# A change to a kernel

A Trainium2 kernel in Tile. Each change is traced through the code before it is run; then its result is given, and at the end why.

## The inputs

From the reference program:

~~~python
kernel_name = 'mk_gnn_resnorm_d1_gnn_r8_e7dcf2'
_drawn_inputs = setup_inputs
def setup_inputs(seed: int=0):
    np.random.seed(seed)
    _w = jnp.asarray
    def _rec_inputs():
        import jax
        import jax.numpy as jnp
        _gk = jax.random.key(seed)
        x = -0.0008691 + 1 * jax.random.normal(jax.random.fold_in(_gk, 1), (12500, 128), jnp.float32)
        src = jax.random.randint(jax.random.fold_in(_gk, 2), (400000,), 0, 12500, jnp.int32)
        dst = jax.random.randint(jax.random.fold_in(_gk, 3), (400000,), 0, 12500, jnp.int32)
        _o = jnp.argsort(dst, stable=True)
        src = src[_o]
        dst = dst[_o]
        edge_type_2 = jax.random.randint(jax.random.fold_in(_gk, 12), (400000,), 0, 2, jnp.int32)
        return (x, src, dst, edge_type_2)
    x, src, dst, edge_type_2 = _rec_inputs()
    def _L0_gnn_setup():
        import jax, jax.numpy as jnp
        import numpy as np
        IN_DIM = 128
        OUT_DIM = 128
        N_NODES = 1250
        N_EDGES = 80000
        key = jax.random.key(seed)
        ks = jax.random.split(key, 9)
        X = jax.random.normal(ks[0], (N_NODES, IN_DIM), dtype=jnp.float32)
        edge_index = jax.random.randint(ks[1], (2, N_EDGES), 0, N_NODES, dtype=jnp.int64)
        edge_types = jax.random.randint(ks[2], (N_EDGES,), 0, 2, dtype=jnp.int64)
        s = 1.0 / np.sqrt(IN_DIM)
        W_data = jax.random.uniform(ks[3], (OUT_DIM, IN_DIM), minval=-s, maxval=s, dtype=jnp.float32)
        b_data = jax.random.uniform(ks[4], (OUT_DIM,), minval=-s, maxval=s, dtype=jnp.float32)
        W_control = jax.random.uniform(ks[5], (OUT_DIM, IN_DIM), minval=-s, maxval=s, dtype=jnp.float32)
        b_control = jax.random.uniform(ks[6], (OUT_DIM,), minval=-s, maxval=s, dtype=jnp.float32)
        W_self = jax.random.uniform(ks[7], (OUT_DIM, IN_DIM), minval=-s, maxval=s, dtype=jnp.float32)
        b_self = jax.random.uniform(ks[8], (OUT_DIM,), minval=-s, maxval=s, dtype=jnp.float32)
        return {'X': X, 'edge_index': edge_index, 'edge_types': edge_types, 'W_data': W_data, 'b_data': b_data, 'W_control': W_control, 'b_control': b_control, 'W_self': W_self, 'b_self': b_self}
    _L0_gnn_all = _L0_gnn_setup()
    _L0_gnn_in = {k: v for k, v in _L0_gnn_all.items() if k in ('W_data', 'b_data', 'W_control', 'b_control', 'W_self', 'b_self')}
    del _L0_gnn_all
    return {'x': x, 'src': src, 'dst': dst, 'edge_type_2': edge_type_2, 'L0_gnn_W_data': _L0_gnn_in['W_data'], 'L0_gnn_b_data': _L0_gnn_in['b_data'], 'L0_gnn_W_control': _L0_gnn_in['W_control'], 'L0_gnn_b_control': _L0_gnn_in['b_control'], 'L0_gnn_W_self': _L0_gnn_in['W_self'], 'L0_gnn_b_self': _L0_gnn_in['b_self']}
def setup_inputs(seed=0):
    import zlib
    import numpy as np
    out = dict(_drawn_inputs(seed))
    spreads = {}
    factors = {'L0_gnn_b_self': 3.344}
    for name, (base, spread) in spreads.items():
        noise = np.random.default_rng([zlib.crc32(name.encode()), seed]).standard_normal(out[name].shape)
        drawn = base * np.exp(spread * noise) if base else spread * noise
        out[name] = jnp.asarray(drawn.astype(out[name].dtype))
    for name, factor in factors.items():
        out[name] = (out[name] * factor).astype(out[name].dtype)
    return out
~~~

## The kernel

This version passes the check below. Parts that the changes do not touch are left out, as marked.

~~~python
from contextlib import ExitStack
import concourse.bass as bass
import concourse.tile as tile
from concourse import mybir
from concourse._compat import with_exitstack
from concourse.masks import make_identity
FP = mybir.dt.float32
BF = mybir.dt.bfloat16
I32 = mybir.dt.int32
AF = mybir.ActivationFunctionType
OP = mybir.AluOpType
AX = mybir.AxisListType
PSUM = bass.MemoryType.PSUM
DRAM = bass.MemoryType.DRAM
P = 128
D = 128
N = 12500
E = 400000
NC = E // P
GC = 125
NG = NC // GC
GN = P * GC * N // E
PB = 5
PL = 25
EC = 20
CQ = EC // 4
NE = 5
NWIN = 2 * NE
LAG = 2
DPC = P * N // E
PAD = 10
PW = DPC + 2 * PAD
EW = 88
AW = PW + DPC * (PL - 1)
WMAX = max(AW, EW)
M0 = 50
R = 640
CAP = 32
NBLK = -(-N // P)
NQ = 25
NCELL = 4 * NQ
OVF = 64
TOP = 7
HOLD = 18
AHEAD = 14
ACC_ROWS = 99 * P
EPS = 1e-5
# ... lines 48 to 63 left out
):
    nc = tc.nc
    const = ctx.enter_context(tc.tile_pool(name="const", bufs=1))
    ident = const.tile([P, P], FP, name="ident")
    make_identity(nc, ident)
    eps = const.tile([P, 1], FP, name="eps")
    nc.vector.memset(eps, EPS)
    wT = const.tile([P, 3, D], FP, name="wT")
    brow = const.tile([1, 3, D], FP, name="brow")
    bad = const.tile([1, 1], I32, name="bad")
# ... lines 74 to 80 left out
def finish_rows(nc, fp, h, rows, k, eps, dest):
    st = fp.tile([P, 2, 6], FP, name="st")
    mv = fp.tile([P, 2, 2], FP, name="mv")
# ... lines 84 to 86 left out
    sd = fp.tile([P, 2], FP, name="sd")
    nc.scalar.activation(sd[:rows, :k], mv[:rows, :k, 1], AF.Sqrt, bias=eps[:rows])
    rs = fp.tile([P, 2], FP, name="rs")
    nc.vector.reciprocal(rs[:rows, :k], sd[:rows, :k])
    nm = fp.tile([P, 2], FP, name="nm")
    nc.vector.scalar_tensor_tensor(nm[:rows, :k], mv[:rows, :k, 0], -1.0, rs[:rows, :k], op0=OP.mult, op1=OP.mult)
    o = fp.tile([P, 2, D], FP, name="o")
# ... lines 94 to 98 left out
def merged(*streams):
    for _, _, u in sorted(((at, k, u) for k, us in enumerate(streams) for at, u in us), key=lambda t: t[:2]):
        u()
def evenly(units, a=0.0, b=1.0):
    return [(a + (b - a) * (k + 0.5) / len(units), u) for k, u in enumerate(units)]
def short_path(ctx, tc, const, ident, eps, wT, brow, bad, x, src, dst, etype, ws, bs, out):
    nc = tc.nc
    keep = ctx.enter_context(tc.tile_pool(name="keep", bufs=1))
    dram = ctx.enter_context(tc.tile_pool(name="dram", bufs=1, space=DRAM))
    scr = ctx.enter_context(tc.tile_pool(name="scr", bufs=3, space=DRAM))
    ld = ctx.enter_context(tc.tile_pool(name="ld", bufs=2))
    pre = ctx.enter_context(tc.tile_pool(name="pre", bufs=2))
    big = ctx.enter_context(tc.tile_pool(name="big", bufs=1))
    two = ctx.enter_context(tc.tile_pool(name="two", bufs=2))
    ps1 = ctx.enter_context(tc.tile_pool(name="ps1", bufs=1, space=PSUM))
    ps2 = ctx.enter_context(tc.tile_pool(name="ps2", bufs=3, space=PSUM))
    psg = ctx.enter_context(tc.tile_pool(name="psg", bufs=2, space=PSUM))
    def side():
        return ps1.tile([P, 512], FP, name="side")
    def windows(g):
        c = g * GC
        for i in range(NE):
            yield "p", i, c, PB
            yield "e", i, c + PB, EC
            c += PB + EC
    def of_p(g, i):
        return PL if g % 2 and i == NE - 1 else PB
    def edges(a, c, n):
        return a[c * P:(c + n) * P].rearrange("(p c) -> p c", c=n)
# ... lines 128 to 132 left out
    def load(g, kind):
        names = ("src", "dst", "typ")
        if kind == "e":
            raw[kind, g] = [ld.tile([P, NE, EC], I32, name=f"e{name}") for name in names]
# ... lines 137 to 141 left out
        else:
            raw[kind, g] = [ld.tile([rows_p, P], I32, name=f"p{name}") for name in names]
# ... lines 144 to 150 left out
    first_i = {k: keep.tile([1, NG, NE], I32, name=f"first_{k}") for k in "ep"}
    def load_first(kind):
        for k, i, c, _ in windows(0):
            if k == kind:
                nc.sync.dma_start(
                    out=first_i[k][:, :, i:i + 1],
                    in_=dst.rearrange("(o g e) -> o g e", o=1, g=NG)[:, :, c * P:c * P + 1],
                )
# ... lines 159 to 161 left out
    near_i = keep.tile([rows_p, NG], I32, name="near_i")
    for kind, i, c, _ in windows(0):
# ... lines 164 to 172 left out
    x3 = keep.tile([P, NBLK, 3, D], BF, name="x3")
    rows3 = dram.tile([N, 3 * D], BF, name="rows3")
    step = 14
    def split_x(pool):
        tiles, units = {}, []
        pieces = [(b, min(step, NBLK - b), P) for b in range(0, NBLK, step)]
        b, m, _ = pieces.pop()
        pieces += [(b, m - 1, P), (b + m - 1, 1, N - (NBLK - 1) * P)]
        def at(t, b, m, rows):
            return t[b * P:b * P + (m - 1) * P + rows, :].rearrange("(k p) d -> p k d", p=rows)
        def fetch(b, m, rows):
            t = tiles[b] = pool.tile([P, step, D], FP, name="xt")[:rows, :m, :]
            nc.scalar.dma_start(out=t, in_=at(x, b, m, rows))
        def split(b, m, rows):
            t = tiles.pop(b)
            h, mm, lo = (x3[:rows, b:b + m, j, :] for j in range(3))
            nc.scalar.copy(h, t)
            nc.vector.tensor_sub(t, t, h)
            nc.scalar.copy(mm, t)
            parted.append(nc.vector.tensor_sub(lo, t, mm))
        def store():
            for b, m, rows in pieces:
                nc.sync.dma_start(
                    out=at(rows3, b, m, rows), in_=x3[:rows, b:b + m].rearrange("p k j d -> p k (j d)")
                )
# ... lines 198 to 201 left out
            def unit(k=k, p=p):
                split(*p)
                if k + ahead < len(pieces):
                    fetch(*pieces[k + ahead])
            units.append(unit)
        return units, store
    split_units, store_rows = split_x(pro.enter_context(tc.tile_pool(name="pro", bufs=4)))
    tmp = early.enter_context(tc.tile_pool(name="tmp", bufs=1))
    wn = tmp.tile([P, 3, D], FP, name="wn")
    bias = keep.tile([P, 2, D], BF, name="bias")
# ... lines 212 to 215 left out
    def iota(shape, pattern, base, mult, name):
        t = tmp.tile([P] + shape, I32, name=name)
        nc.gpsimd.iota(t, pattern=pattern, base=base, channel_multiplier=mult)
        return t
    def table(n, base, name):
        t = keep.tile([P, n], BF, name=name)
        nc.vector.tensor_copy(t, iota([n], [[1, n]], base, 0, f"{name}_i"))
        return t
    cell_col = keep.tile([P, NCELL], BF, name="cell_col")
# ... lines 225 to 230 left out
    ident_b = keep.tile([P, P], BF, name="ident_b")
    nc.vector.tensor_copy(ident_b, ident)
    lane_f = keep.tile([P, 1], FP, name="lane_f")
    nc.vector.tensor_copy(lane_f, iota([1], [[0, 1]], 0, 1, "i3"))
    zero = keep.tile([P, 1], FP, name="zero")
    nc.vector.memset(zero, 0.0)
    start1 = keep.tile([P, 1], FP, name="start1")
# ... lines 238 to 240 left out
    left = keep.tile([P, 1], FP, name="left")
# ... lines 242 to 246 left out
    blks = [keep.tile([P, NE, 2 * EC], BF, name=f"blk{k}") for k in range(3)]
    for t in blks:
        nc.vector.memset(t, -1.0)
    slot_col = keep.tile([P, TOP, OVF], BF, name="slot_col")
    nc.vector.tensor_copy(slot_col, iota([TOP, OVF], [[-1, TOP], [1, OVF]], 0, 0, "i5"))
    om_all = keep.tile([P, TOP + 1, OVF], BF, name="om_all")
    nc.vector.memset(om_all, 0.0)
    ltri = keep.tile([P, 4, P], BF, name="ltri")
    free, own = iota([4, P], [[P // 4, 4], [1, P]], 0, 0, "i6"), iota([4], [[P // 4, 4]], 0, 1, "i7")
    own_f = tmp.tile([P, 4], FP, name="own_f")
# ... lines 257 to 259 left out
    for a in range(4):
        nc.vector.tensor_scalar(ltri[:, a, :], free[:, a, :], own_f[:, a:a + 1], None, op0=OP.is_gt)
    one_col = keep.tile([P, P], BF, name="one_col")
    nc.vector.memset(one_col, 0.0)
    nc.vector.memset(one_col[:, 0:6], 1.0)
    scale = tmp.tile([1, 2, P], BF, name="scale")
    nc.vector.memset(scale[:, 0, :], 128.0)
    nc.vector.memset(scale[:, 1, :], 1.0)
    worst = keep.tile([P, 3, P], FP, name="worst")
    nc.vector.memset(worst, 0.0)
    over_n = keep.tile([P, len(each_e)], BF, name="over_n")
    halves = tmp.tile([1, 2, NG * NE], I32, name="halves")
# ... lines 272 to 275 left out
    halves_b = tmp.tile([1, 2, NG * NE], BF, name="halves_b")
    nc.vector.tensor_copy(halves_b, halves)
    fin0 = side()
    for i in range(2):
        nc.tensor.matmul(fin0[:, :NG * NE], scale[:, i, :], halves_b[:, i, :], start=(i == 0), stop=(i == 1))
    node0 = keep.tile([P, NG, NE], FP, name="node0")
    nc.vector.tensor_copy(node0, fin0[:, :NG * NE].rearrange("p (g w) -> p g w", w=NE))
    def places_after(ins):
        with tc.issue_after(ins.ins):
            places_and_weights()
    def places_and_weights():
        near = raw["near"] = keep.tile([rows_p, NG], FP, name="near")
        from_i = tmp.tile([rows_p, 1], I32, name="from_i")
        from_f = tmp.tile([rows_p, 1], FP, name="from_f")
        nc.gpsimd.iota(from_i, pattern=[[0, 1]], base=-PAD, channel_multiplier=DPC)
        nc.vector.tensor_copy(from_f, from_i)
        for k in range(1, NE):
            ge = raw[f"ge{k}"] = tmp.tile([rows_p, 1], FP, name=f"ge{k}")
            nc.vector.tensor_scalar(
                ge, from_f, float(DPC * PB * k - PAD), float(-DPC * PB), op0=OP.is_ge, op1=OP.mult
            )
        for k in range(1, NE):
            nc.vector.tensor_add(from_f, from_f, raw.pop(f"ge{k}"))
        nc.vector.tensor_scalar(near, near_i, from_f, None, op0=OP.add)
        place = tmp.tile([1, 2, NG, NWIN], FP, name="place")
        ref = tmp.tile([1, NG, NE, 2], I32, name="ref")
        nc.gpsimd.iota(ref, pattern=[[GN, NG], [0, NE], [-PAD, 2]], base=PAD - M0, channel_multiplier=0)
        ref = ref.rearrange("o g e k -> o g (e k)")
        least = tmp.tile([1, NG, NWIN], FP, name="least")
        for i, (_, _, c, _) in enumerate(windows(0)):
            nc.vector.memset(least[:, :, i:i + 1], float(max(0, c * DPC - PAD)))
        for at, k in enumerate("pe"):
                each = place[:, 0].rearrange("o g (i k) -> o g i k", k=2)[:, :, :, at]
                nc.vector.tensor_tensor(
                    each, first_i[k], ref.rearrange("o g (i k) -> o g i k", k=2)[:, :, :, at], op=OP.subtract
                )
        nc.vector.tensor_tensor(place[:, 1], place[:, 0], least, op=OP.max)
        nc.vector.tensor_scalar(place[:, 1], place[:, 1], float(R - WMAX), None, op0=OP.min)
        place_i = raw["place"] = keep.tile([1, NG, NWIN], I32, name="place_i")
        nc.vector.tensor_copy(place_i, place[:, 1])
        nc.vector.tensor_tensor(place[:, 0], place[:, 0], place[:, 1], op=OP.not_equal)
        nc.vector.tensor_reduce(worst[0:1, 2, 0:1], place[:, 0].rearrange("o g w -> o (g w)"), AX.X, OP.max)
        wps = side()
        for i in range(3):
            nc.tensor.transpose(wps[:, i * D:(i + 1) * D], wn[:, i, :], ident)
        nc.scalar.copy(wT, wps[:, :3 * D].rearrange("p (i d) -> p i d", d=D))
    b_parts = dram.tile([3, 3, D], BF, name="b_parts")
    def bparts():
        part = tmp.tile([1, 3, 3, D], BF, name="part")
        rest = tmp.tile([1, 3, D], FP, name="rest")
        nc.vector.tensor_copy(part[:, 0], brow)
        nc.vector.tensor_tensor(rest, brow, part[:, 0], op=OP.subtract)
        nc.vector.tensor_copy(part[:, 1], rest)
        nc.vector.tensor_tensor(part[:, 2], rest, part[:, 1], op=OP.subtract)
        nc.sync.dma_start(
            out=b_parts.rearrange("j i d -> (j i d)").rearrange("(o e) -> o e", o=1),
            in_=part.rearrange("o j i d -> o (j i d)"),
        )
    def bias_rows():
        for at in [at + k for at in range(0, P, CAP) for k in (0, 3)]:
            nc.sync.dma_start(out=bias[at:at + 3, :, :], in_=b_parts[:, 0:2, :])
        nc.sync.dma_start(out=bias[6:9, 0, :], in_=b_parts[:, 2, :])
    codes = {}
    def code_of(rel, typ, width, k, kind):
        rows, n = rel.shape
        w = worst[:rows, k, :n]
        nc.vector.scalar_tensor_tensor(w, rel, float(1 - width), w, op0=OP.add, op1=OP.max)
        nc.vector.scalar_tensor_tensor(w, rel, -1.0, w, op0=OP.mult, op1=OP.max)
        second = pre.tile([rows, n], FP, name=f"{kind}sec")
        nc.vector.tensor_scalar(second, typ, 0.0, float(width), op0=OP.not_equal, op1=OP.mult)
        code = pre.tile([rows, n], FP, name=f"{kind}code")
        nc.vector.scalar_tensor_tensor(code, rel, 1.0 if kind == "e" else 0.0, second, op0=OP.add, op1=OP.add)
        return code
    def twice(name, t):
        t2 = pre.tile(list(t.shape) + [2], BF, name=name, bufs=3)
        nc.scalar.copy(t2, t.rearrange("p (n o) -> p n o", o=1).to_broadcast(list(t2.shape)))
        return t2
    def prep_p(g):
        s, d, t = raw.pop(("p", g))
        n = rows_p
        sf = pre.tile([n, P], FP, name="psf")
        rel = pre.tile([n, P], FP, name="prel")
        def first():
            nc.vector.tensor_copy(sf, s)
            nc.vector.tensor_scalar(rel, d, raw["near"][:, g:g + 1], None, op0=OP.subtract)
            codes["n", g] = code_of(rel, t, PW, 0, "p")
        def then():
            ps = side()
            nc.tensor.transpose(ps[:, :n], sf, ident[:n, :n])
            nc.tensor.transpose(ps[:, 128:128 + n], codes.pop(("n", g)), ident[:n, :n])
            idx = pre.tile([P, n], I32, name="pidx", bufs=3)
            nc.scalar.copy(idx, ps[:, :n])
            codes["p", g] = (idx, twice("pcol2", ps[:, 128:128 + n]))
        return [first, then]
    def prep_e(g):
        s, d, t = (a.rearrange("p i c -> p (i c)") for a in raw.pop(("e", g)))
        n = NE * EC
        rel = pre.tile([P, n], FP, name="erel")
        shape = [P, NE, EC]
        nc.vector.tensor_tensor(
            rel.rearrange("p (i c) -> p i c", c=EC), d.rearrange("p (i c) -> p i c", c=EC),
            node0[:, g].rearrange("p (i o) -> p i o", o=1).to_broadcast(shape), op=OP.subtract,
        )
        code = code_of(rel, t, EW, 1, "e")
        parts = pre.tile([P, 2, n], I32, name="parts")
# ... lines 381 to 384 left out
        pk = pre.tile([P, n], FP, name="pk")
        nc.vector.scalar_tensor_tensor(pk, s, 256.0, code, op0=OP.mult, op1=OP.add)
        vals2 = pre.tile([P, n, 2, 2], BF, name="vals2", bufs=3)
# ... lines 388 to 390 left out
    slots = {}
    def select(sel, col, code2):
        rows, n, width = sel.shape
        shape = [rows, n, width // 2, 2]
        nc.vector.tensor_tensor(
            sel.rearrange("p n (w t) -> p n w t", t=2),
            col[:rows].rearrange("p (o w t) -> p o w t", o=1, t=2).to_broadcast(shape),
            code2.rearrange("p n (o t) -> p n o t", o=1).to_broadcast(shape),
            op=OP.is_equal,
        )
        return sel
    def spare_slots(w, at):
        if w < 0:
            return [lambda: None] * 4
        s = slots[w]
        def over_before():
            nc.tensor.matmul(
                at["ahead"][:, 500:501], ltri[:, 0, :], over_n[:, w:w + 1], start=True, stop=True, skip_group_check=True
            )
        def over_matrix():
            s["om"] = om_all.rearrange("p k o -> p (k o)")
            nc.vector.tensor_scalar(om_all[:, :TOP], slot_col, at["ahead"][:, 500:501], None, op0=OP.is_equal)
        def turn():
            for k in range(TOP):
                nc.tensor.matmul(
                    at["rk"][:, 504:507], s["om"][:, k * OVF:k * OVF + P], s["bits"][:, :, k],
                    start=(k == 0), stop=(k == TOP - 1), skip_group_check=True,
                )
        def keep():
            code = s["code"][:OVF, NQ - 1:NQ]
            nc.scalar.copy(code, at["rk"][:OVF, 506:507].rearrange("p (n o) -> p n o", o=1).to_broadcast(list(code.shape)))
            part = two.tile([OVF, 2], FP, name="part")
            nc.scalar.copy(part, at["rk"][:OVF, 504:506])
            idx = two.tile([OVF, 1], I32, name="idx")
            nc.scalar.activation(idx, part[:, 0:1], AF.Identity, bias=part[:, 1:2], scale=128.0)
            s["idx"] = idx
        return [over_before, over_matrix, turn, keep]
    def give_slots(w):
        g, i = each_e[w]
# ... lines 430 to 432 left out
        def block_matrix():
            O = s["held"] = two.tile([P, EC * NCELL], BF, name="O")
            s["O"] = O.rearrange("p (c j) -> p c j", j=NCELL)
            select(s["O"], cell_col, blk2)
        def same_lane():
            eq = big.tile([P, EC, EC], BF, name="eq")
            shape = [P, EC, EC // 2, 2]
            run = bass.AP(tensor=blk.tensor, offset=blk.offset, ap=[blk.ap[0], [1, EC], [2, EC // 2], [1, 2]])
            nc.vector.tensor_tensor(
                eq.rearrange("p a (b t) -> p a b t", t=2),
                blk2.rearrange("p a (o t) -> p a o t", o=1).to_broadcast(shape),
                run,
                op=OP.is_equal,
            )
            s["eq"] = eq
        def fours():
            h = s["prod"] = big.tile([P, EC, NCELL], BF, name="prod")
            nc.vector.tensor_add(h[:, :2 * CQ], s["O"][:, :2 * CQ], s["O"][:, 2 * CQ:])
            nc.vector.tensor_add(h[:, 2 * CQ:3 * CQ], h[:, :CQ], h[:, CQ:2 * CQ])
        def before():
            s["ahead"] = side()
            cols = s["ahead"][:, :CQ * NCELL].rearrange("p (c j) -> p c j", j=NCELL)
            for a in range(4):
                cells = slice(a * NQ, (a + 1) * NQ)
                nc.tensor.matmul(
                    cols[:, :, cells], ltri[:, a, :], s["prod"][:, 2 * CQ:3 * CQ, cells],
                    start=(a == 0), stop=(a == 3), skip_group_check=True,
                )
            spares = s["spares"] = spare_slots(w - 1, s)
            spares[0]()
        def ranks():
            ahead = two.tile([P, NCELL], BF, name="ahead")
            with nc.allow_low_precision(reason="whole numbers; those over 256 need not be exact"):
                nc.vector.tensor_reduce(
                    ahead, s["ahead"][:, :CQ * NCELL].rearrange("p (c j) -> p j c", j=NCELL), AX.X, OP.add
                )
            prod = s["prod"]
# ... lines 470 to 473 left out
            half = big.tile([P, EC, h], BF, name="half")
# ... lines 475 to 477 left out
            found = two.tile([P, EC], FP, name="found")
            nc.vector.tensor_reduce(found, half[:, :, :26], AX.X, OP.add)
            rank = s["rank"] = two.tile([P, EC, 2], BF, name="rank")
            nc.vector.tensor_copy(rank, found.rearrange("p (c o) -> p c o", o=1).to_broadcast([P, EC, 2]))
        def over():
            key = two.tile([P, EC], FP, name="key")
            nc.vector.scalar_tensor_tensor(key, s["rank"][:, :, 0], CAP - 0.5, pk, op0=OP.is_ge, op1=OP.mult)
            top = two.tile([P, 8], FP, name="top")
            nc.vector.max(top, key)
            full = two.tile([P, 8], FP, name="full")
            nc.vector.tensor_scalar(full, top, 0.0, None, op0=OP.is_gt)
            with nc.allow_low_precision(reason="a whole number up to 8"):
                nc.vector.tensor_reduce(over_n[:, w:w + 1], full, AX.X, OP.add)
            top_i = two.tile([P, 8], I32, name="top_i")
            nc.vector.tensor_copy(top_i, top)
            bits = two.tile([P, 3, 8], I32, name="bits")
# ... lines 494 to 498 left out
            s["bits"] = two.tile([P, 3, 8], BF, name="bits_b")
            nc.scalar.copy(s["bits"], bits)
        def rank_matrix():
            rm = select(big.tile([P, EC, CAP], BF, name="rm"), rank_col, s["rank"])
            rv = s["rv"] = two.tile([P, EC, 2, CAP], BF, name="rv")
            shape = [P, EC, 2, CAP // 2, 2]
            nc.vector.tensor_tensor(
                rv.rearrange("p c v (r t) -> p c v r t", t=2),
                rm.rearrange("p c (o r t) -> p c o r t", o=1, t=2).to_broadcast(shape),
                vals2.rearrange("p c v (o t) -> p c v o t", o=1).to_broadcast(shape),
                op=OP.mult,
            )
        def put():
            s["rk"] = side()
            for c in range(EC):
                m = P if c < EC - 1 else NCELL
                nc.tensor.matmul(
                    s["rk"][:m, :2 * CAP], s["held"][:, c * NCELL:c * NCELL + m], s["rv"][:, c].rearrange("p v r -> p (v r)"),
                    start=(c == 0), stop=(c == EC - 1), skip_group_check=True,
                )
        def spread():
            cell = s["cell"] = two.tile([P, 2 * CAP], BF, name="cell")
            nc.scalar.copy(cell, s["rk"][:, :2 * CAP])
            there = scr.tile([NCELL, CAP], BF, name="there")
            nc.sync.dma_start(out=there[:, :], in_=cell[:NCELL, :CAP])
            pick = s["pick"] = two.tile([P, NCELL, CAP], BF, name="pick")
            nc.sync.dma_start(
                out=pick.rearrange("p j r -> p (j r)"),
                in_=there.rearrange("(o j) r -> o (j r)", o=1).to_broadcast([P, NCELL * CAP]),
            )
        def turn_codes():
            for a in range(4):
                nc.tensor.matmul(
                    s["rk"][CAP * a:CAP * (a + 1), 100:100 + NQ], s["cell"][:, CAP:], ident_b[:, a * NQ:(a + 1) * NQ],
                    start=True, stop=True, skip_group_check=True,
                )
        def keep_codes():
            s["spares"][2]()
            rk = s["rk"]
            code = s["code"] = two.tile([P, NQ, 2], BF, name="code")
            at = rk[:, 100:100 + NQ].rearrange("p (n o) -> p n o", o=1)
            nc.scalar.copy(code, at.to_broadcast(list(code.shape)))
            s["spares"][3]()
# ... lines 542 to 545 left out
    def pick_matrix(w):
        def half(a, b):
            t = slots[w]["pick"][:, a:b].rearrange("p j r -> p (j r)")
            nc.vector.tensor_scalar(t, t, lane_f, None, op0=OP.is_equal)
        return [(0.6, lambda: half(0, NCELL))]
    acc, added, parts_in = {}, [], {}
    def sums():
        return ps2.tile([P, 512], FP, name="sums")
    def cells_of(ps, width, k):
        return ps[:, k * 2 * width:(k + 1) * 2 * width]
    def add_rows(out, msg, sel, start, stop):
        for j in range(3):
            nc.tensor.matmul(
                out, msg[:, j * D:(j + 1) * D], sel, start=(start and j == 0), stop=stop, skip_group_check=True
            )
    lap = R - GN
    acc_start = dram.tile([P, 4, R], FP, name="acc_start")
    def begin_acc(g):
        if g not in acc:
            acc[g] = fp.tile([P, 4, R], FP, name="acc")
            if g > 1:
                nc.sync.dma_start(out=acc[g], in_=acc_start)
                return
            at = lap if g else 0
            for cells, start in (
                (acc[g][:, 0:2, :], zero), (acc[g][:, 2, at:], start1), (acc[g][:, 3, :], zero), (acc[g][:, 2, :at], zero)
            ):
                if cells.shape[-1]:
                    shape = list(cells.shape)
                    start = start.rearrange("p (o c) -> p o c", o=1) if len(shape) == 3 else start
                    nc.scalar.copy(cells, start.to_broadcast(shape))
            if g == 1:
                nc.sync.dma_start(out=acc_start, in_=acc[g])
    def pass_on(g):
        assert parts_in[g] == NWIN - g % 2
        if g + 1 < NG:
            begin_acc(g + 1)
            added.append(nc.vector.tensor_add(acc[g + 1][:, :, :lap], acc[g + 1][:, :, :lap], acc[g][:, :, GN:]))
    def accumulate(g, i, ps, wide, width):
        begin_acc(g)
        parts_in[g] = parts_in.get(g, 0) + 1
        with tc.issue_after(added[-2].ins) if len(added) > 1 else ExitStack():
            at = nc.vector.value_load(raw["place"][0:1, g, i:i + 1], min_val=0, max_val=R - WMAX)
        win = acc[g][:, :, bass.ds(at, width)]
        added.append(nc.vector.tensor_add(win, win, ps[:, :4 * wide].rearrange("p (a w) -> p a w", w=wide)[:, :, :width]))
    to_fetch = [(g, i, c) for g in range(NG) for i in range(NE) for c in range(of_p(g, i))]
    fetched, due, spare = [], [], []
    def fetch():
        g, i, c = to_fetch.pop(0)
        msg = mp.tile([P, 3 * D], BF, name="msg")
        at = i * PB + c
        fetched.append(msg)
        return nc.gpsimd.indirect_dma_start(
            out=msg, out_offset=None, in_=rows3[:, :],
            in_offset=bass.IndirectOffsetOnAxis(ap=codes["p", g][0][:, at:at + 1], axis=0),
        )
    def paced(now, gate):
        if spare:
            gather = spare.pop()()
        elif to_fetch and due[len(due) - len(to_fetch)] <= now:
            gather = fetch()
        else:
            return
        tc.add_manual_dep(
            gather.ins, gate.ins.name,
            mybir.DependencyInfo(mybir.DependencyClass.Sync, mybir.DependencyReason.DATA), reason="paced",
        )
    def gathered(g, i):
        n = of_p(g, i)
        s = {}
        def choose():
            sel = sp.tile([P, PL, 2 * PW], BF, name="psel")[:, :n]
            s["sel"] = select(sel, near_col, codes["p", g][1][:, i * PB:i * PB + n])
        def chunk(c):
# ... lines 620 to 627 left out
            add_rows(rows, s["msg"], sel, c == 0, c == n - 1)
            nc.tensor.matmul(cnt, one_col, sel, start=False, stop=(c == n - 1), skip_group_check=True)
            if c == n - 1:
                accumulate(g, 2 * i, s["ps"], AW, PW + DPC * (n - 1))
        return evenly([lambda c=c: chunk(c) for c in range(n)])
    def spare_rows(w):
        msg = slots[w]["last"] = two.tile([P, 3 * D], BF, name="last")
        return nc.gpsimd.indirect_dma_start(
            out=msg[:OVF, :], out_offset=None, in_=rows3[:, :],
            in_offset=bass.IndirectOffsetOnAxis(ap=slots[w]["idx"], axis=0),
        )
    def picked(w, tiled, ending, fin_used, before):
# ... lines 640 to 642 left out
        def choose(q0, n=8):
            sel = select(sp.tile([P, 9, 2 * EW], BF, name="esel")[:, :n], code_col, slots[w]["code"][:, q0:q0 + n])
            for k in range(n):
                s["sel"][q0 + k] = sel[:, k]
        def pick(ps, q, a0=0):
            for a in range(a0, 4):
                last = nc.tensor.matmul(
                    ps[CAP * a:CAP * (a + 1), :], slots[w]["pick"][:, a * NQ + q, :],
                    x3[:, 4 * q + a - a0].rearrange("p j d -> p (j d)"), start=True, stop=True, skip_group_check=True,
                )
            return last
        def rows(q):
            ps = psg.tile([P, pair, 512], FP, name="got")
            msg = two.tile([P, pair, 3 * D], BF, name="emsg", bufs=5)
            for k in range(pair):
                last = pick(ps[:, k, :3 * D], q + k)
                s["msg"][q + k] = msg[:, k, :]
            nc.scalar.copy(msg, ps[:, :, :3 * D])
            return last
        def last_rows():
            q = NQ - 1
            ps = psg.tile([P, pair, 512], FP, name="got")[:, 0] if fin_used else side()
            pick(ps[:, :3 * D], q, 2)
            nc.scalar.copy(s["msg"][q][OVF:, :], ps[OVF:, :3 * D])
        def count(q):
            if q == 0:
                s["ps"] = sums()
            nc.tensor.matmul(
                cells_of(s["ps"], EW, 1)[CAP * (q % 4):CAP * (q % 4 + 1), :], one_col[:, :CAP], s["sel"][q],
                start=(q < 4), stop=(q + 4 >= NQ), skip_group_check=True,
            )
        def add(q0, q1):
            for q in range(q0, q1):
                add_rows(cells_of(s["ps"], EW, 0), s["msg"].pop(q), s["sel"][q], False, q == NQ - 1)
        def unit(t):
            if t == 1 and w > 0:
                spare.append(lambda: spare_rows(w))
            for q in range(t * per, (t + 1) * per, pair):
# ... lines 681 to 690 left out
            if t == 2:
                assert not spare
                s["msg"][NQ - 1] = slots[w]["last"]
            if t == 3:
                choose(16, 9)
# ... lines 696 to 698 left out
            if t == turns - 2:
                last_rows()
            if t == 1 and before:
                before()
            if t > 0:
# ... lines 704 to 706 left out
        def end():
            early, *more = tiled.get(turns, [lambda: None])
            early()
            add((turns - 1) * per, NQ)
            for u in more:
                u()
            accumulate(g, 2 * i + 1, s["ps"], EW, EW)
        turns = (NQ - 1) // per
        return evenly([lambda t=t: unit(t) for t in range(turns)]), end
    soon = {NE - 2: (0, 1, 2), NE - 1: (3, 4)}
    assert (starts["p"][NE - 1]) * DPC - PAD >= 3 * (P - 3)
    def finish(g, ks):
        full = P - 3
        tiles = []
        for k in ks:
            a, b = min(k * full, GN), min(k * full + full, GN + M0)
            a = M0 if g == 0 and k == 0 else a
            tiles.append((g * GN - M0 + a, a, b - a))
        return finish_batch(g, tiles)
    def finish_batch(g, tiles):
        s = {}
        k = len(tiles)
        full = max(t[2] for t in tiles)
        def begin():
            s["xs"] = fp.tile([P, 4, D], FP, name="xs")
            for i, (_, _, rows) in enumerate(tiles):
                if rows < full:
                    nc.vector.memset(s["xs"][:, i, :], 1.0)
            for i, (n, _, rows) in enumerate(tiles):
                nc.sync.dma_start(out=s["xs"][:rows, i, :], in_=x[n:n + rows, :])
        def counts():
            a, b = tiles[0][1], tiles[-1][1] + tiles[-1][2]
            cnt = fp.tile([P, 2, 512], BF, name="cnt", bufs=1)
            s["cnt"] = cnt[:, :, :b - a]
            nc.scalar.copy(s["cnt"], acc[g][:, 2:4, a:b])
            nc.vector.scalar_tensor_tensor(
                s["cnt"], s["cnt"], left, acc[g][:, 2:4, a:b], op0=OP.mult, op1=OP.add
            )
        def turn():
            ps = side()
            s["xT"] = fp.tile([P, 512], FP, name="xT", bufs=1)
            for i, (_, _, rows) in enumerate(tiles):
                nc.tensor.transpose(ps[:, i * P:i * P + rows], s["xs"][:rows, i, :], ident[:rows, :rows])
            for i, (_, _, rows) in enumerate(tiles):
                nc.scalar.copy(s["xT"][:, i * P:i * P + rows], ps[:, i * P:i * P + rows])
        def product(i):
            if i == 0:
                s["ph"] = side()
            _, c, rows = tiles[i]
            terms = [(s["xT"][:, i * P:i * P + rows], wT[:, 2, :])]
            terms += [(acc[g][:, t, c:c + rows], wT[:, t, :]) for t in range(2)]
            at = c - tiles[0][1]
            terms += [(s["cnt"][:, t, at:at + rows], bias[:, t, :]) for t in range(2)]
            for j, (left, right) in enumerate(terms):
                nc.tensor.matmul(
                    s["ph"][:rows, i * D:(i + 1) * D], left, right, start=(j == 0), stop=(j == len(terms) - 1)
                )
        def norm():
            h = s["h"] = fp.tile([P, 4, D], FP, name="h")
            st = fp.tile([P, 4, 6], FP, name="st")
            mv = s["mv"] = fp.tile([P, 4, 2], FP, name="mv")
            for i, (_, _, rows) in enumerate(tiles):
                nc.vector.scalar_tensor_tensor(
                    h[:rows, i, :], s["ph"][:rows, i * D:(i + 1) * D], 0.0, s["xs"][:rows, i, :], op0=OP.max, op1=OP.add
                )
            for i, (_, _, rows) in enumerate(tiles):
                if rows < full:
                    nc.vector.memset(mv[:, i, :], 1.0)
                nc.vector.bn_stats(st[:rows, i, :], h[:rows, i, :])
                nc.vector.bn_aggr(mv[:rows, i, :], st[:rows, i, :])
        def write():
            h, mv = s["h"], s["mv"]
            rows = full
            sd = fp.tile([P, 4], FP, name="sd")
            nc.scalar.activation(sd[:rows, :k], mv[:rows, :k, 1], AF.Sqrt, bias=eps[:rows])
            rs = fp.tile([P, 4], FP, name="rs")
            nc.vector.reciprocal(rs[:rows, :k], sd[:rows, :k])
            nm = fp.tile([P, 4], FP, name="nm")
            nc.vector.scalar_tensor_tensor(
                nm[:rows, :k], mv[:rows, :k, 0], -1.0, rs[:rows, :k], op0=OP.mult, op1=OP.mult
            )
            for i, (n, _, r) in enumerate(tiles):
                nc.scalar.activation(
                    h[:r, i, :], h[:r, i, :], AF.Identity, bias=nm[:r, i:i + 1], scale=rs[:r, i:i + 1]
                )
                nc.sync.dma_start(out=out[n:n + r, :], in_=h[:r, i, :])
        return [begin, counts, turn] + [lambda i=i: product(i) for i in range(k)] + [norm, write]
    pairs = len(each_e)
    begun = {}
    def last_spares():
        at = {"ahead": side()}
        s = spare_slots(pairs - 1, at)
        def turn():
            at["rk"] = side()
            s[2]()
        return {6: [lambda: None, turn, s[3]]}, [(0.1, s[0]), (0.28, s[1])]
    def begin_slots(w):
        slots[w], a, b = give_slots(w)
        begun[w] = b
        return [u for _, u in a]
    def all_slots(w):
        units = begin_slots(w) + [u for _, u in begun.pop(w)]
        return units + [u for t in sorted(slots[w]["tiled"]) for u in slots[w]["tiled"][t]]
    split_units.pop(0)()
    prep_e(0)
    merged([(1.5, lambda: places_after(parted[2]))], evenly(all_slots(0) + all_slots(1)), evenly(split_units))
    bparts()
    early.close()
    pro.close()
    mp = ctx.enter_context(tc.tile_pool(name="msg", bufs=HOLD))
    sp = ctx.enter_context(tc.tile_pool(name="sel", bufs=2))
    fp = ctx.enter_context(tc.tile_pool(name="fin", bufs=2))
    merged(pick_matrix(0))
    for u in begin_slots(2):
        u()
    store_rows()
    spare_rows(0)
    bias_rows()
    load(1, "e")
    load(1, "p")
    for u in prep_p(0):
        u()
    chunks, closed, rest = {}, {}, []
    total = sum(of_p(g, i) for g in range(NG) for i in range(NE))
    n = 0
    for p in range(NG * NE):
        for _, u in gathered(*divmod(p, NE)):
            at = LAG + (n + 0.5) * (pairs - LAG) / total
            chunks.setdefault(int(at), []).append((at % 1, u))
            due.append(at)
            n += 1
        closed.setdefault(int(at), []).append(p)
    due[:] = [(LAG - 0.1) * (k + 0.5) / AHEAD for k in range(AHEAD)] + due[:-AHEAD]
    def ending():
        pass
    for w in range(pairs):
        g, i = each_e[w]
        more = []
        if i == 1 and g + 1 < NG:
            more.append((0.1, lambda: prep_e(g + 1)))
        if i == 1 and g + 1 < NG:
            more += evenly(prep_p(g + 1), 0.1, 0.7)
        if i == 3 and g + 2 < NG:
            load(g + 2, "e")
            load(g + 2, "p")
        tiled, begin = {}, []
        if w + 2 < pairs:
            tiled, begin = slots[w + 2]["tiled"], begun.pop(w + 2)
        elif w + 2 == pairs:
            tiled, begin = last_spares()
        if w + 3 < pairs:
            more += [(0.55, lambda: [u() for u in begin_slots(w + 3)])]
        units, ending = picked(w, tiled, ending, bool(rest), begin.pop(0)[1] if begin else None)
        merged(
            chunks.pop(w, []),
            units,
            begin,
            pick_matrix(w + 1) if w + 1 < pairs else [],
            more,
            evenly(rest, 0.1),
        )
        slots.pop(w)
        rest = []
        for p in closed.pop(w, []):
            gp, ip = divmod(p, NE)
            if ip == NE - 1:
                rest.append(lambda gp=gp: pass_on(gp))
                if gp < NG - 1:
                    rest += finish(gp, range(4))
                if gp + 2 < NG:
                    rest.append(lambda gp=gp: begin_acc(gp + 2))
            if gp == NG - 1 and ip in soon:
                rest += finish(gp, soon[ip])
    ending()
    for u in rest:
        u()
    far = keep.tile([P, 5], FP, name="far")
    nc.vector.tensor_reduce(far[:, :3], worst, AX.X, OP.max)
    nc.vector.tensor_reduce(far[:, 3:4], over_n, AX.X, OP.max)
    nc.vector.tensor_scalar(far[:, 3:4], far[:, 3:4], float(TOP), None, op0=OP.subtract)
    pf = side()
    nc.tensor.matmul(pf[:, :pairs], one_col, over_n, start=True, stop=True)
    nc.vector.tensor_reduce(far[:, 4:5], pf[:, :pairs], AX.X, OP.max)
    nc.vector.tensor_scalar(far[:, 4:5], far[:, 4:5], float(OVF), None, op0=OP.subtract)
    nc.vector.tensor_single_scalar(far, far, 0.0, op=OP.is_gt)
    nc.tensor.transpose(pf[:5, 128:128 + P], far, ident)
    most4 = keep.tile([5, 1], FP, name="most4")
    nc.vector.tensor_reduce(most4, pf[:5, 128:128 + P], AX.X, OP.max)
    nc.tensor.transpose(pf[:1, 256:261], most4, ident[:5, :5])
    one_i = keep.tile([1, 1], FP, name="one_i")
    nc.vector.tensor_reduce(one_i, pf[:1, 256:261], AX.X, OP.max)
    nc.vector.tensor_copy(bad, one_i)
def long_path(ctx, tc, ident, eps, wT, brow, x, src, dst, etype, out):
    nc = tc.nc
    dram = ctx.enter_context(tc.tile_pool(name="dram", bufs=1, space=DRAM))
    lc = ctx.enter_context(tc.tile_pool(name="lconst", bufs=1))
    lw = ctx.enter_context(tc.tile_pool(name="lwork", bufs=3))
    lps = ctx.enter_context(tc.tile_pool(name="lps", bufs=1, space=PSUM))
    blocks = [(t, min(2, N // P - t), P) for t in range(0, N // P, 2)] + [(N // P, 1, N % P)]
    table = dram.tile([2 * N, D], FP, name="table")
    acc = dram.tile([ACC_ROWS, D], FP, name="acc")
    zeros = lc.tile([P, 33 * D], FP, name="zeros")
    nc.vector.memset(zeros, 0.0)
    acc_z = acc.rearrange("(p r) d -> p (r d)", p=P)
    for i in range(3):
        nc.sync.dma_start(out=acc_z[:, i * 33 * D:(i + 1) * 33 * D], in_=zeros)
    ones = lc.tile([1, P], FP, name="lones")
    nc.vector.memset(ones, 1.0)
    before = lc.tile([P, P], FP, name="before")
    nc.vector.memset(before, 1.0)
    nc.gpsimd.affine_select(
        out=before, in_=before, pattern=[[-1, P]], compare_op=OP.is_gt, fill=0.0, base=0, channel_multiplier=1
    )
    spare_i = lc.tile([P, 1], I32, name="spare_i")
    nc.gpsimd.iota(spare_i, pattern=[[0, 1]], base=N, channel_multiplier=1)
    spare = lc.tile([P, 1], FP, name="spare")
    nc.vector.tensor_copy(spare, spare_i)
    def rows_T(t, k, rows):
        xt = lw.tile([P, 2, D], FP, name="lx")
        n0, nn = t * P, (k - 1) * P + rows
        nc.scalar.dma_start(out=xt[:rows, :k, :], in_=x[n0:n0 + nn, :].rearrange("(k p) d -> p k d", p=rows))
        pT = lps.tile([P, 2, P], FP, name="lpT")
        for i in range(k):
            nc.tensor.transpose(pT[:, i, :rows], xt[:rows, i, :], ident[:rows, :rows])
        xT = lw.tile([P, 2, P], FP, name="lxT")
        nc.scalar.copy(xT[:, :k, :rows], pT[:, :k, :rows])
        return xt, xT
    table2 = table.rearrange("(n t) d -> n (t d)", t=2)
    for t, k, rows in blocks:
        n0, nn = t * P, (k - 1) * P + rows
        _, xT = rows_T(t, k, rows)
        y = lw.tile([P, 2, 2 * D], FP, name="y")
        for i in range(k):
            pY = lps.tile([P, 2 * D], FP, name="pY")
            nc.tensor.matmul(pY[:rows, :], xT[:, i, :rows], wT[:, 0:2, :], start=True, stop=False)
            nc.tensor.matmul(pY[:rows, :], ones[:, :rows], brow[:, 0:2, :], start=False, stop=True)
            nc.scalar.copy(y[:rows, i, :], pY[:rows, :])
        nc.sync.dma_start(out=table2[n0:n0 + nn, :].rearrange("(k p) d -> p k d", p=rows), in_=y[:rows, :k, :])
    def column(a, c):
        t = lw.tile([P, 1], I32, name="col_i")
        nc.sync.dma_start(out=t, in_=a.rearrange("(c p o) -> c p o", p=P, o=1)[bass.ds(c, 1)].rearrange("c p o -> p (c o)"))
        f = lw.tile([P, 1], FP, name="col_f")
        return t, f
    with tc.For_i(0, NC, 1) as c:
        s_i, s_f = column(src, c)
        nc.vector.tensor_copy(s_f, s_i)
        t_i, t_f = column(etype, c)
        nc.vector.tensor_scalar(t_f, t_i, 0.0, None, op0=OP.not_equal)
        row = lw.tile([P, 1], I32, name="row")
        nc.vector.tensor_scalar(row, s_f, 2.0, t_f, op0=OP.mult, op1=OP.add)
        d_i, d_f = column(dst, c)
        nc.vector.tensor_copy(d_f, d_i)
        away = lw.tile([P, 1], FP, name="away")
        nc.vector.tensor_sub(away, spare, d_f)
        msg = lw.tile([P, D], FP, name="lmsg")
        nc.gpsimd.indirect_dma_start(
            out=msg, out_offset=None, in_=table[:, :], in_offset=bass.IndirectOffsetOnAxis(ap=row, axis=0)
        )
        pd = lps.tile([P, P], FP, name="pd")
        nc.tensor.transpose(pd, d_f.to_broadcast([P, P]), ident)
        same = lw.tile([P, P], FP, name="same")
        nc.vector.tensor_scalar(same, pd, d_f, None, op0=OP.is_equal)
        prior = lw.tile([P, P], FP, name="prior")
        nc.vector.tensor_mul(prior, same, before)
        dup = lw.tile([P, 1], FP, name="dup")
        nc.vector.tensor_reduce(dup, prior, AX.X, OP.max)
        to = lw.tile([P, 1], I32, name="to")
        nc.vector.tensor_scalar(to, dup, away, d_f, op0=OP.mult, op1=OP.add)
        pm = lps.tile([P, D], FP, name="pm")
        nc.tensor.matmul(pm, same, msg, start=True, stop=True)
        old = lw.tile([P, D], FP, name="old")
        nc.gpsimd.indirect_dma_start(
            out=old, out_offset=None, in_=acc[:, :], in_offset=bass.IndirectOffsetOnAxis(ap=to, axis=0)
        )
        nc.vector.tensor_add(old, old, pm)
        nc.gpsimd.indirect_dma_start(
            out=acc[:, :], out_offset=bass.IndirectOffsetOnAxis(ap=to, axis=0), in_=old, in_offset=None
        )
    for t, k, rows in blocks:
        n0, nn = t * P, (k - 1) * P + rows
        at = lambda a: a[n0:n0 + nn, :].rearrange("(k p) d -> p k d", p=rows)
        xt, xT = rows_T(t, k, rows)
        s = lw.tile([P, 2, D], FP, name="s")
        nc.sync.dma_start(out=s[:rows, :k, :], in_=at(acc))
        ph = lps.tile([P, 2, D], FP, name="lph")
        for i in range(k):
            nc.tensor.matmul(ph[:rows, i, :], xT[:, i, :rows], wT[:, 2, :], start=True, stop=False)
            nc.tensor.matmul(ph[:rows, i, :], ones[:, :rows], brow[:, 2, :], start=False, stop=True)
        nc.vector.tensor_add(s[:rows, :k, :], s[:rows, :k, :], ph[:rows, :k, :])
        h = lw.tile([P, 2, D], FP, name="h")
        nc.vector.scalar_tensor_tensor(
            h[:rows, :k, :], s[:rows, :k, :], 0.0, xt[:rows, :k, :], op0=OP.max, op1=OP.add
        )
        finish_rows(nc, lw, h, rows, k, eps, at(out))
_INS = [
# ... lines 1002 to 1004 left out
def kernel(**inputs):
# ... lines 1006 to 1010 left out
    for name in _INS:
        a = _np.ascontiguousarray(inputs[name])
        arrays[f"in_{name}_dram"] = a
        args.append(
            nc.dram_tensor(f"in_{name}_dram", a.shape, mybir.dt.from_np(a.dtype), kind="ExternalInput").ap()
        )
    args.append(nc.dram_tensor("out_0_dram", (N, D), FP, kind="ExternalOutput").ap())
# ... lines 1018 to 1022 left out
~~~

## The check

Each version is built for the chip and then run in the instruction-level simulator with its race detector on. The run must end, and the outputs must be finite and agree with the reference within bounds. A version can fail by a data race, a semaphore race, a deadlock, NaN or inf, wrong values, a read of memory that it has not written, or a refusal by the build. The simulator fills memory that was never written with NaN and refuses most reads of bytes that still belong to an earlier tile. Tile gives a tile its slot at its first write; tiles of one tag take their slots in the order in which the code first writes them, while other ready work may be reordered; a deadlock over slots is found when the kernel is built. The race detector takes semaphore waits and drains, with what follows from them, as order. Queue order serves between TensorE's matmuls and transposes, except in the row-tile case below; on another engine it does not order a compute instruction's write after an earlier compute instruction's read, whatever the distance. It also counts as data races, when nothing orders them, two engines on one PSUM bank and 32-partition quadrant, reads included; two matmuls from different row tiles of one tiling mode into one bank and quadrant; and two Pool instructions in which different Q7 cores both read or both write the same 16 partitions, the cores being counted from each operand's start partition. A wait on an engine's compute instruction covers its earlier compute instructions. Most reads of SBUF or PSUM bytes last written under another tensor's name are refused, padding included.

## Change 1, to the kernel above

~~~diff
--- before.py
+++ after.py
@@ -800,6 +800,23 @@
             at["rk"] = side()
             s[2]()
         return {6: [lambda: None, turn, s[3]]}, [(0.1, s[0]), (0.28, s[1])]
+    def check_all():
+        far = keep.tile([P, 5], FP, name="far")
+        nc.vector.tensor_reduce(far[:, :3], worst, AX.X, OP.max)
+        nc.vector.tensor_reduce(far[:, 3:4], over_n, AX.X, OP.max)
+        nc.vector.tensor_scalar(far[:, 3:4], far[:, 3:4], float(TOP), None, op0=OP.subtract)
+        pf = side()
+        nc.tensor.matmul(pf[:, :pairs], one_col, over_n, start=True, stop=True)
+        nc.vector.tensor_reduce(far[:, 4:5], pf[:, :pairs], AX.X, OP.max)
+        nc.vector.tensor_scalar(far[:, 4:5], far[:, 4:5], float(OVF), None, op0=OP.subtract)
+        nc.vector.tensor_single_scalar(far, far, 0.0, op=OP.is_gt)
+        nc.tensor.transpose(pf[:5, 128:128 + P], far, ident)
+        most4 = keep.tile([5, 1], FP, name="most4")
+        nc.vector.tensor_reduce(most4, pf[:5, 128:128 + P], AX.X, OP.max)
+        nc.tensor.transpose(pf[:1, 256:261], most4, ident[:5, :5])
+        one_i = keep.tile([1, 1], FP, name="one_i")
+        nc.vector.tensor_reduce(one_i, pf[:1, 256:261], AX.X, OP.max)
+        nc.vector.tensor_copy(bad, one_i)
     def begin_slots(w):
         slots[w], a, b = give_slots(w)
         begun[w] = b
@@ -856,6 +873,10 @@
             tiled, begin = last_spares()
         if w + 3 < pairs:
             more += [(0.55, lambda: [u() for u in begin_slots(w + 3)])]
+        if w + 1 == pairs:
+            closes = [at for at, _ in chunks[w]][-1 - of_p(NG - 1, NE - 1)]
+            (xs, *most), (xs2, cnt2, turn2, *last) = (finish(NG - 1, soon[i]) for i in (NE - 2, NE - 1))
+            more += [(0.05, xs), (0.06, xs2), (0.98, turn2), (0.3, check_all)] + evenly(most, closes + 0.01, 0.97)
         units, ending = picked(w, tiled, ending, bool(rest), begin.pop(0)[1] if begin else None)
         merged(
             chunks.pop(w, []),
@@ -875,27 +896,9 @@
                     rest += finish(gp, range(4))
                 if gp + 2 < NG:
                     rest.append(lambda gp=gp: begin_acc(gp + 2))
-            if gp == NG - 1 and ip in soon:
-                rest += finish(gp, soon[ip])
     ending()
-    for u in rest:
+    for u in rest + [cnt2] + last:
         u()
-    far = keep.tile([P, 5], FP, name="far")
-    nc.vector.tensor_reduce(far[:, :3], worst, AX.X, OP.max)
-    nc.vector.tensor_reduce(far[:, 3:4], over_n, AX.X, OP.max)
-    nc.vector.tensor_scalar(far[:, 3:4], far[:, 3:4], float(TOP), None, op0=OP.subtract)
-    pf = side()
-    nc.tensor.matmul(pf[:, :pairs], one_col, over_n, start=True, stop=True)
-    nc.vector.tensor_reduce(far[:, 4:5], pf[:, :pairs], AX.X, OP.max)
-    nc.vector.tensor_scalar(far[:, 4:5], far[:, 4:5], float(OVF), None, op0=OP.subtract)
-    nc.vector.tensor_single_scalar(far, far, 0.0, op=OP.is_gt)
-    nc.tensor.transpose(pf[:5, 128:128 + P], far, ident)
-    most4 = keep.tile([5, 1], FP, name="most4")
-    nc.vector.tensor_reduce(most4, pf[:5, 128:128 + P], AX.X, OP.max)
-    nc.tensor.transpose(pf[:1, 256:261], most4, ident[:5, :5])
-    one_i = keep.tile([1, 1], FP, name="one_i")
-    nc.vector.tensor_reduce(one_i, pf[:1, 256:261], AX.X, OP.max)
-    nc.vector.tensor_copy(bad, one_i)
 def long_path(ctx, tc, ident, eps, wT, brow, x, src, dst, etype, out):
     nc = tc.nc
     dram = ctx.enter_context(tc.tile_pool(name="dram", bufs=1, space=DRAM))
~~~

### Trace

1. The diff, in order.
   - Hunk 1 wraps the old tail in `check_all()`. It uses `keep` tiles `far`, `most4`, `one_i`, one `side()` tile `pf`, and writes `bad`.
   - Hunk 2 adds to `more`, for the last `w`: `begin` of two finish batches of group NG-1, `check_all` at 0.3, the rest of the first batch spread over `closes + 0.01` to 0.97, and `turn2` at 0.98.
   - Hunk 3 drops the `soon` branch from the closing loop, runs `rest + [cnt2] + last` after `ending()`, and deletes the old tail.

2. Numbers. NC = 3125, NG = 25, GN = 500, DPC = 4, PW = 24, AW = 120. With five pairs per group, `pairs` is 125, so the last w is 124 (g = 24, i = 4). Even groups have 25 p chunks and odd ones 45, so `total` = 13·25 + 12·45 = 865. The spacing is 123/865 = 0.1422.

3. Is the index behind `closes` valid? Chunk 864 sits at 2 + 864.5·0.1422 = 124.93. Going back: .787, .645, .502, .360, .218, .076. `chunks[124]` thus has seven entries. `of_p(24, 4)` is 5 because 24 is even, and index -6 is n = 859 at .218. Chunks 860 to 864 are window i = 4, so n = 859 is the last chunk of p window i = 3, whose `accumulate` is issued at .218. The list is read before `chunks.pop(w, [])`. The index is right.

4. Positions of `most`. `finish(24, (0,1,2))` returns begin, counts, turn, three products, norm, write. After `xs` is taken, seven units spread from .228 to .97 in steps of .106: counts .281, turn .387, products .493, .599, .705, norm .811, write .917. The second batch unpacks as begin, counts, turn, then `last` = two products, norm, write. The unpacking fits both lists.

5. Are columns 0 to 374 of `acc[24]` final at .281? Tiles k = 0, 1, 2 are [0,125), [125,250), [250,375). The windows still open are p i = 4 (accumulate at .929) and e i = 4 (in `ending()` after the loop). p i = 4 starts at chunk 100, so `least` is 100·4 - 10 = 390; e i = 4 starts at chunk 105, giving 410. `op=OP.max` with `least` clamps the runtime place to at least these, and 520, the upper clamp, is above both. Neither touches columns below 375, whatever the data. The assertion on `starts` states the same 390 >= 375.

6. And e window i = 3? It is the `end` of w = 123, passed as `ending` into `picked(124, ...)`. The call sits in partly hidden `unit`. `last_spares` keys its list with 6, and `end` reads `tiled.get(turns)`, which suggests turns = 6, with units at .083, .25, .417. A call in t = 0 or t = 1 comes before .281. The hidden lines are not guessed at further; the names in `end`, where the last adds precede the next pair's bulk, agree with an early call. `pass_on(23)` belongs to p = 119, n = 839, at 121.37, so it ran in w = 122.

7. Are the inputs of `check_all` complete at .3 of w = 124? `worst` is written by `code_of` in `prep_p` and `prep_e`; the last calls are for g + 1 = 24 at g = 23, i = 1, well before. `worst[0:1, 2, 0:1]` is written in the prologue. `over_n[:, 124]` is written in `over`, part of slot work begun at w = 121 and popped at w = 122 by `begun.pop(w + 2)`; `over_before` already reads that column at w = 123. Nothing later writes either tile, so the flag has the same value as before.

8. Are its operands legal? These are the earlier instructions unchanged: the one_col/over_n product writes `pairs` (at most 125) fp32 columns, followed by transposes into columns 128 to 255 and 256 to 260, all inside one 512-word bank. `over_n`, `ident` and `bad` exist by then. `far`, `most4` and `one_i` are taken once, so `keep` does not grow.

9. The single `side` slot (`ps1`, bufs=1). For w = 124, w + 2 = 126 exceeds `pairs`, so `tiled` and `begin` are empty. The side tiles of `check_all` and of the two finish batches are first written in this order: `pf` .3, `turn` .387, `ph` .493, `turn2` .98, then the second `ph`. `pf` ends before `turn` writes. What about `last_rows`? It picks `psg` only if `fin_used`, which is `bool(rest)`. `closed[123]` has p = 122 (n = 854, at 123.51), ip = 2, so `rest` is empty and `fin_used` is False. `last_rows`, at t = 4 (.75), therefore takes `side()` while `ph` still awaits `norm` at .811.

10. Does that make a cycle? The `pick` matmuls need the slot, hence the release of `ph`, hence the DVE reads in `norm`. `norm` needs the three products (.493 to .705, all written before), `xs` and its own fp tiles. None needs `last_rows`: its copy feeds only `s["msg"][24]`, used by `add` in `end`. `norm` comes later in code on another engine, but it is ready work and may be scheduled past the blocked pick. There is no second first-write of tag `side` between them. It costs a stall; the chain of waits is acyclic.

11. Slots of `fp`. `xs` has two slots: `xs` at .05, `xs2` at .06. Earlier holders from `finish(23)` ran in w = 122. `xT` (bufs=1): the second is first written at .98, after the products read the first. `cnt` (bufs=1): the second is written in `cnt2`, after `ending()`. `h`, `st`, `mv`, `sd` have at most two generations. Each old release depends only on earlier units.

12. Second batch: k = 3 is columns 375 to 499, k = 4 is 500 to 549 with 50 rows, padded by the memset at `rows < full`. Both read `acc` only through `cnt2` and `last`, after `ending()`. `turn2` reads just `xs2`. `rest` then holds `pass_on(24)`; its count 10 is reached after `ending()`, and it adds nothing as g + 1 = NG.

13. Could the early reads of `acc[24]` race the writes at `bass.ds(at, width)`? The reads precede both remaining accumulates in code, so Tile tracks write after read, and the real bytes (from column 390 up) are disjoint from columns 0 to 374. Output rows 11950 to 12324 are written once.

14. Weighing. No missing writer, stale column or slot cycle appears. The riskiest access is the early `counts` and `product` read of `acc[24]`, closed by the max with `least`; next is `last_rows` taking `side` inside the life of `ph`, closed by `norm` being independent of it. What remains is the hidden place of the `ending` call. A pass is expected.

Verdict before the run: it passes the check (chance of passing: 82 in 100).

### Result

The version passed the check. It also gave the right result on a Trainium2 chip.

## Why change 1 passed

A near version deadlocked:

~~~text
DeadlockException: Deadlock detected!
Tile xT_51250 (needed by I-51254, InstTensorCopy from kernel.py::751) is waiting for a slot of tag 'xT' (without tag= or offset=, a tile's tag is its name) of pool 'fin' (bufs=1); all of that tag's slots are held by xT_51117.
If the tiles on a line above must be live at the same time, raise bufs= for their tag or give some of them another tag.
  line 1021, in kernel: with tile.TileContext(nc) as tc:
~~~

From that version to this one:

~~~diff
--- before.py
+++ after.py
@@ -877,5 +877,5 @@
             closes = [at for at, _ in chunks[w]][-1 - of_p(NG - 1, NE - 1)]
             (xs, *most), (xs2, cnt2, turn2, *last) = (finish(NG - 1, soon[i]) for i in (NE - 2, NE - 1))
-            more += [(0.05, xs), (0.06, xs2), (0.15, turn2), (0.3, check_all)] + evenly(most, closes + 0.01, 0.97)
+            more += [(0.05, xs), (0.06, xs2), (0.98, turn2), (0.3, check_all)] + evenly(most, closes + 0.01, 0.97)
         units, ending = picked(w, tiled, ending, bool(rest), begin.pop(0)[1] if begin else None)
         merged(
~~~

The easiest place to break is the single `xT` slot. `s["xT"] = fp.tile([P, 512], FP, name="xT", bufs=1)` is taken by `turn`, and that batch's `product` units read it. The last pair now interleaves two batches. `most` puts the first batch's `turn` at about 0.447 and its three products at 0.542, 0.637 and 0.732. `(0.98, turn2)` comes after them, so the second `xT` waits only for work already written. Its own products are in `last`, run after `ending()`.

The near version differs in one number, `(0.15, turn2)`. There the second batch takes `xT` first, and the first batch's `turn` at 0.447 finds the slot held. The message says this: `xT_51250` waits for tag `xT` of pool `fin` (bufs=1), held by `xT_51117`. The holder is likely the second batch's tile. Its release needs the products in `last`, whose `ph` takes the one `side` slot after the first batch's `ph`. That earlier `ph` is filled from the first batch's `xT`, which closes the cycle.

The deciding rules are tiles of one tag being first written in code order, stated with the check, and `bufs=1` in the code; the slot shortage is named by the message. The early reads of `acc[24]` are safe as well: `least` holds the open windows at column 390 or higher, above the 375 columns read.

The trace in hindsight. The forecast was right. Step 11 decided it: "the second is first written at .98, after the products read the first". Steps 5 and 9 to 10 closed the other real risks.

Step 2 is false in "five pairs per group". `assert parts_in[g] == NWIN - g % 2`, with `of_p` giving 25 chunks to the last p window of an odd group, leaves odd groups four e windows. So `pairs` is 13·5 + 12·4 = 113, the last w is 112 and the spacing is 111/865 = 0.1283. The w numbers and positions that later steps derive from it are off as well: `chunks[112]` has eight entries, n = 859 closes at .294, `counts` is at .352, `turn` at .447, the products at .542, .637 and .732, `norm` at .827, `write` at .922, and the last accumulate of a p window at .936. The order of the units that the argument uses stays the same.

Step 11 is false in "at most two generations": `finish` runs once for each of groups 0 to 23 and twice for group 24, so 26 batches share those tags. Step 9's first list of `side` tiles leaves out the one in `last_rows`, at about 0.75 between `ph` and `turn2`, which the same step then adds, and the one that `turn` of `last_spares` takes in the previous pair's `ending`, before `pf`.

The result settles the doubt over `last_rows` taking `side` during the life of `ph`, and the place of the `ending` call in the hidden `unit` lines. Step 6 rested on those lines.

To carry over. When units of two batches are interleaved by position numbers, list for each `bufs=1` tag the first writes in code order. Check that each holder's last reader does not depend on the tile waiting behind it, through other single-slot tags too.
